# A change to a kernel

A Trainium2 kernel in raw Bass. Each change is traced through the code before it is run; then its result is given, and at the end why.

## The inputs

The reference program's inputs, by name, type and shape:

~~~text
x: float32 [2500, 256]
src: int32 [40000]
dst: int32 [40000]
edge_attr_256: float32 [40000, 256]
L0_gnn_W_l_f: float32 [128, 256]
L0_gnn_b_l_f: float32 [128]
L0_gnn_W_r_f: float32 [128, 256]
L0_gnn_W_l_b: float32 [128, 256]
L0_gnn_b_l_b: float32 [128]
L0_gnn_W_r_b: float32 [128, 256]
L0_gnn_gamma: float32 [256]
L0_gnn_beta: float32 [256]
L0_mix_wq: float32 [256, 256]
L0_mix_wk: float32 [256, 256]
L0_mix_wv: float32 [256, 256]
L0_mix_wo: float32 [256, 256]
L0_mix_bo: float32 [256]
L0_mix_ln_k_g: float32 [64]
L0_mix_ln_k_b: float32 [64]
L0_mix_ln_v_g: float32 [64]
L0_mix_ln_v_b: float32 [64]
L0_ffn_router_w: float32 [8, 256]
L0_ffn_w1: float32 [8, 256, 256]
L0_ffn_b1: float32 [8, 256]
L0_ffn_w2: float32 [8, 256, 256]
L0_ffn_b2: float32 [8, 256]
L1_gnn_W1: float32 [256, 256]
L1_gnn_b1: float32 [256]
L1_gnn_W2: float32 [256, 256]
L1_gnn_b2: float32 [256]
L1_mix_Wqkv: float32 [256, 768]
L1_mix_Wout: float32 [256, 256]
L1_mix_gamma: float32 [256]
L1_ffn_W1: float32 [256, 1024]
L1_ffn_b1: float32 [1024]
L1_ffn_Wg: float32 [1024, 8]
L1_ffn_bg: float32 [8]
L1_ffn_Wd: float32 [8, 1024, 256]
L1_ffn_bd: float32 [8, 256]
~~~

## The kernel

This version passes the check below. Parts that the changes do not touch are left out, as marked.

~~~python
import math
from contextlib import ExitStack, nullcontext
import concourse.bass as bass
from concourse import mybir
F32 = mybir.dt.float32
F16 = mybir.dt.float16
BF16 = mybir.dt.bfloat16
I32 = mybir.dt.int32
I16 = mybir.dt.int16
ALU = mybir.AluOpType
ACT = mybir.ActivationFunctionType
AX = mybir.AxisListType
NODES, DIM, EDGES = 2500, 256, 40000
P = 125
TILES = NODES // P
KB = DIM // 128
CHUNK = 4 * P
CHUNKS = NODES // CHUNK
EDGE_TILES = EDGES // P
BLOCKS, SET_BLOCKS, LANE_BLOCKS = -(-EDGES // 128), 8, 2
LANE, LANES_AT_ONCE = 32, 4
SETS = -(-BLOCKS // SET_BLOCKS)
LANES = SETS * LANES_AT_ONCE
# ... lines 24 to 29 stand in the diff
HEAD0, HEAD1 = DIM // HEADS0, DIM // HEADS1
LN_EPS = 1e-5
STRIP = 25
STRIPS = NODES // STRIP
# ... lines 34 to 39 left out
RECORDS, RECORD = EDGES // ALIGNED + 1, 128 + 128 + ALIGNED
HALF = DIM // 2
# ... lines 42 to 44 left out
def load_rows(engine, out, in_, sem):
    cut = P // 16 * 16
    engine.dma_start(out[:cut], in_[:cut]).then_inc(sem, 16)
    engine.dma_start(out[cut:P], in_[cut:P]).then_inc(sem, 16)
class Chain:
    def __init__(self, sem):
        self.sem, self.n = sem, 0
# ... lines 52 to 60 left out
    def sb(self, name, shape, dtype=F32, scope=None):
        return (scope or self.ctx).enter_context(self.nc.sbuf_tensor(name, shape, dtype))
    def ps(self, name, shape, dtype=F32, scope=None):
        return (scope or self.ctx).enter_context(self.nc.psum_tensor(name, shape, dtype))
    def sem(self, name, recycled=True):
        sem = self.free.pop() if self.free else self.ctx.enter_context(self.nc.semaphore(name))
        if recycled:
            self.used.append(sem)
        return sem
    def retire(self):
        done, self.used = self.used, []
# ... lines 72 to 75 left out
    for sem in semaphores:
# ... lines 77 to 98 left out
def layer_norm(p, c, name, x, xn, xn_T, measured_before=False):
# ... lines 100 to 105 left out
        turned = p.ps(f"{name}_turned", [128, 4, 512], scope=scope)
# ... lines 107 to 156 left out
        self.A, self.ident, self.wide = A, c.ident, wide
        G = self.GROUPS
        sb = lambda name, shape, dtype=F32: p.sb("ek_" + name, shape, dtype, scope)
        sem = lambda name, recycled=True: p.sem("ek_" + name, recycled)
# ... lines 161 to 167 left out
        late = adj[:, TILES - 5:, :].rearrange("p t n -> p (t n)")
# ... lines 169 to 187 left out
        self.places_turned, self.keys_turned_bank, self.turned = places[:, 0:WINDOWS], keys[:, 0:WINDOWS], keys[0:1, 0:P]
# ... lines 189 to 283 left out
def neighbour_sums(p, c, A, made_first, ek, adj, x, xn, xn_T, parts, sums, row_size, w_kv):
    nc = p.nc
    BATCHES, RING = 4, 4
# ... lines 287 to 291 left out
        sb = lambda n, shape, dtype=F32: p.sb(f"nm_{n}", shape, dtype, scope)
        sem = lambda n: p.sem(f"nm_{n}")
# ... lines 294 to 299 left out
        ident = sb("ident", [P, P], F16)
# ... lines 301 to 304 left out
        banks = p.ps("nm_banks", [128, 8, 512], scope=scope)
        acc, turned, total, projected = banks[:P, 0:2], banks[:P, 2:4].bitcast(F16), banks[:, 4:6], banks[:P, 6:8]
# ... lines 307 to 313 left out
        w_loaded, sized, w_turned, w_kept = sem("w_loaded"), sem("sized"), sem("w_turned"), sem("w_kept")
        projected_ready, high_ready, low_ready = sem("projected_ready"), sem("high_ready"), sem("low_ready")
        made, hot_ready, hot_used = sem("made"), sem("hot_ready"), sem("hot_used")
        pool_hot_ready, keys_ready = sem("pool_hot_ready"), sem("keys_ready")
        window_kept, turn_ready, turn_kept = sem("window_kept"), sem("turn_ready"), sem("turn_kept")
# ... lines 319 to 484 left out
                def project(t):
                    pe.wait_ge(copied, t + 1)
                    if t >= 2:
                        pe.wait_ge(low_ready, t - 1)
                    for k in range(KB):
                        last = nc.tensor.matmul(projected[:, t % 2, 0:DIM], xn_T[:, k, t * P:(t + 1) * P], w[:, k, :],
                                                start=(k == 0), stop=(k == KB - 1))
                    last.then_inc(projected_ready, 1)
# ... lines 493 to 590 left out
def general_sums(p, c, A, flag, parts, sums):
    nc = p.nc
    SUB, GROUP, BATCH = 2, 2, 4
    BLOCKS, GROUPS, BATCHES = EDGE_TILES // SUB, TILES // GROUP, TILES // BATCH
    W = HALF + 1
    with ExitStack() as scope:
        sb = lambda n, shape, dtype=F32: p.sb(f"gs_{n}", shape, dtype, scope)
        sem = lambda n: p.sem(f"gs_{n}")
# ... lines 599 to 607 left out
        rows = p.ps("gs_rows", [P, CHUNKS, 512], scope=scope)
        turned = p.ps("gs_turned", [P, 2, 512], F32, scope)
# ... lines 610 to 748 left out
    BANKS = 4
    SIDE = DIM + 1
    with ExitStack() as scope:
        sb = lambda name, shape, dtype=F32: p.sb("la_" + name, shape, dtype, scope)
# ... lines 753 to 768 left out
        projected = p.ps("la_projected", [P, BANKS, 512], scope=scope)
        vk = p.ps("la_vk", [128, KB, 512], scope=scope)
        product = p.ps("la_product", [128, KB, 512], scope=scope)
        sem = lambda n: p.sem("la_" + n)
        loaded, projected_ready, kept, squared, summed = sem("loaded"), sem("projected_ready"), sem("kept"), sem("squared"), sem("summed")
# ... lines 774 to 803 left out
                def project(t):
                    if t >= BANKS:
                        pe.wait_ge(kept, t - BANKS + 1)
                        pe.wait_ge(squared, t - BANKS + 1)
                    for k in range(KB):
                        last = nc.tensor.matmul(projected[:, t % BANKS, :], xn_T[:, k, t * P:(t + 1) * P], w_kv[:, k, :],
                                                start=(k == 0), stop=(k == KB - 1))
                    last.then_inc(projected_ready, 1)
# ... lines 812 to 930 left out
        self.A = A
        self.rows, self.columns = p.sb("sg_w_r", [128, KB, DIM], scope=scope), p.sb("sg_columns", [HALF, 3, 2], scope=scope)
        self.bo = p.sb("sg_bo", [P, DIM], scope=scope)
        self.w_loaded, self.loaded = p.sem("sg_w_loaded", False), p.sem("sg_loaded", False)
# ... lines 935 to 941 left out
    done = p.retire()
    with ExitStack() as scope:
        sb = lambda name, shape, dtype=F32: p.sb("sg_" + name, shape, dtype, scope)
        w_r, columns, bo, w_loaded, loaded = weights.rows, weights.columns, weights.bo, weights.w_loaded, weights.loaded
# ... lines 946 to 951 left out
        turned = p.ps("sg_turned", [HALF, 2, 512], scope=scope)
        mixed = p.ps("sg_mixed", [P, 2, 512], scope=scope)
        back = p.ps("sg_back", [P, 2, 512], scope=scope)
        sem = lambda n: p.sem("sg_" + n)
# ... lines 956 to 1081 left out
        self.A = A
# ... lines 1083 to 1096 left out
        sb = lambda name, shape, dtype=F32: p.sb("el_" + name, shape, dtype, scope)
        sem = lambda name: p.sem("el_" + name)
# ... lines 1099 to 1104 left out
        self.up_i, self.up, self.down = sb("up_i", [TILES, SETS], I32), sb("up", [TILES, SETS]), sb("down", [TILES, SETS])
        self.start_i, self.start, self.end = sb("start_i", [TILES, 1], I32), sb("start", [TILES, 1]), sb("end", [TILES, 1])
        self.limit_i, self.limit = sb("limit_i", [TILES, 1], I32), sb("limit", [TILES, 1])
        self.offset_i, self.offset = sb("offset_i", [128, 1], I32), sb("offset", [128, 1])
        self.first, self.stop, self.spread = sb("first", [TILES, 1]), sb("stop", [TILES, 1]), sb("spread", [TILES, 1])
        self.loaded, self.reduced, self.stored, self.spread_out = sem("loaded"), sem("reduced"), sem("stored"), sem("spread_out")
# ... lines 1111 to 1195 left out
        sb = lambda n, shape, dtype=F32: p.sb(f"{name}_{n}", shape, dtype, scope)
# ... lines 1197 to 1238 left out
    def __init__(self, p, c, scope, name, top, rows=P, before=None, number=None):
        self.nc, self.c, self.top, self.rows = p.nc, c, top, rows
        self.tiles = (top * NODES + EXPERTS * (rows - 1)) // rows
        sb = lambda n, shape, dtype=F32: p.sb(f"{name}_{n}", shape, dtype, scope)
        W = TILES * EXPERTS
        self.width = W
        self.earlier = sb("earlier", [P, P])
# ... lines 1246 to 1251 left out
        self.first = [sb(f"first{i}", [P, EXPERTS]) for i in range(2)]
# ... lines 1253 to 1257 left out
        self.before = p.ps(f"{name}_before", [P, top, W], scope=scope) if before is None else before
# ... lines 1259 to 1324 left out
class Origins:
    def __init__(self, p, scope, name, top, tiles):
        self.nc, self.top, self.tiles = p.nc, top, tiles
        sb = lambda n, shape, dtype=F32: p.sb(f"{name}_{n}", shape, dtype, scope)
# ... lines 1329 to 1338 left out
        self.late = sb("late", [128, tiles])
# ... lines 1340 to 1390 left out
    def scalar_steps(self, act):
        act.wait_ge(self.tiles_hot, 1)
        self.nc.scalar.activation(self.values[:, 0], self.hot_tile[:], ACT.Copy, scale=self.part[:]).then_inc(self.parted, 1)
    def tensor_steps(self, pe, found):
        nc, n = self.nc, self.top * TILES
        pe.wait_ge(self.parted, 2)
        for j in range(n):
            if j % 5 == 0:
# ... lines 1399 to 1405 stand in the diff
    with ExitStack() as scope:
        sb = lambda name, shape, dtype=F32: p.sb("mx_" + name, shape, dtype, scope)
        sem = lambda n, recycled=True: p.sem("mx_" + n, recycled)
        gate = Gate(p, scope, "mg", TOP)
        banks = p.ps("mx_banks", [128, 8, 512], scope=scope)
        by_choice = lambda n: banks[:P, n, 0:TOP * TILES * EXPERTS].rearrange("p (n w) -> p n w", n=TOP)
        way = Dispatch(p, c, scope, "md", TOP, 128, by_choice(1), by_choice(2))
        TILED = way.tiles
# ... lines 1414 to 1424 stand in the diff
        rows = sb("rows", [128, RING, DIM])
        rows_T = sb("rows_T", [128, 2, KB * 128])
# ... lines 1427 to 1433 stand in the diff
        turn_ready, turn_kept, up_ready, pre_ready, hidden_ready = (sem("turn_ready"), sem("turn_kept"), sem("up_ready"),
                                                                    sem("pre_ready"), sem("hidden_ready"))
        back_ready, back_kept, down_ready, result_ready = sem("back_ready"), sem("back_kept"), sem("down_ready"), sem("result_ready")
        written = [sem(f"written{u}", False) for u in range(RESULTS)]
        answered = [[sem(f"answered{n}_{q}") for q in range(CHUNKS)] for n in range(TOP)]
# ... lines 1439 to 1445 stand in the diff
            @block.sync
# ... lines 1447 to 1461 stand in the diff
                sp.wait_ge(stored, 32)
                sp.wait_ge(based, TILES)
                for q in range(CHUNKS):
                    for n in range(TOP):
# ... lines 1466 to 1471 stand in the diff
                way.pool_steps(pool)
                origin.pool_steps(pool)
                for t in range(TILES):
                    nc.gpsimd.tensor_tensor(x[:, t, :], x[:, t, :], xn[:, t, 0:DIM], ALU.add).then_inc(based, 1)
                pool.wait_ge(stored, 32)
                pool.wait_ge(origin.ready, 1)
                for i in range(TILED + RING):
                    if i < TILED:
                        if i >= RING:
                            pool.wait_ge(turn_ready, i - RING + 1)
                        nc.gpsimd.indirect_dma_start(
                            out=rows[:, i % RING, :], out_offset=None, in_=xn_rows, in_offset=bass.IndirectOffsetOnAxis(
                                ap=origin.node[:, i:i + 1].bitcast(mybir.dt.uint32), axis=0)).then_inc(got[i % RING], 16)
                    j = i - RING
                    if j >= 0:
                        pool.wait_ge(result_ready, j + 1)
                        nc.gpsimd.indirect_dma_start(out=answers, out_offset=bass.IndirectOffsetOnAxis(
                            ap=origin.number[:, j:j + 1].bitcast(mybir.dt.uint32), axis=0), in_=result[:, j % RESULTS, :],
                            in_offset=None, bounds_check=TOP * NODES - 1, oob_is_err=False).then_inc(written[j % RESULTS], 16)
            @block.tensor
# ... lines 1492 to 1501 stand in the diff
                    if i >= 2:
                        pe.wait_ge(pre_ready, i - 1)
                    for k in range(KB):
                        last = nc.tensor.matmul(up[:, i % 2, 0:DIM], rows_T[:, i % 2, k * 128:(k + 1) * 128],
                                                w1[:, bass.ds(expert * (KB * DIM) + k * DIM, DIM)], start=(k == 0), stop=(k == KB - 1))
                    last.then_inc(up_ready, 1)
                def turn_back(i):
# ... lines 1509 to 1511 left out
                    for k in range(KB):
                        last = nc.tensor.transpose(back[:, i % 2, k * 128:(k + 1) * 128], hidden[:, i % 2, k * 128:(k + 1) * 128], c.ident[:])
# ... lines 1514 to 1525 stand in the diff
                        for q in range(first, last_chunk):
                            lane = q % 4 * LANE
                            last = nc.tensor.matmul(banks[lane:lane + LANE, 4 + q % 4, 0:CHUNK] if q < 4 else banks[0:LANE, 3, 0:CHUNK],
                                                    router[:, k, :], xn_T[:, k, q * CHUNK:(q + 1) * CHUNK], start=(k == 0), stop=(k == KB - 1))
                            if k == KB - 1:
                                last.then_inc(routed, 1)
                for q in range(CHUNKS):
                    pe.wait_ge(logits_kept, q + 1)
# ... lines 1534 to 1541 stand in the diff
                for i in range(-3, TILED):
                    if i + 3 < TILED:
                        turn(i + 3)
                    if 0 <= i + 2 < TILED:
                        experts[(i + 2) % 3] = owner(pe, i + 2)
                        raise_up(i + 2, experts[(i + 2) % 3])
                    if 0 <= i + 1 < TILED:
# ... lines 1549 to 1554 stand in the diff
                    act.wait_ge(routed, q + 1)
                    lane = q % 4 * LANE
# ... lines 1557 to 1573 stand in the diff
                def then(instruction):
                    chain.tick(instruction)
# ... lines 1576 to 1587 left out
                dve.wait_ge(w_loaded, WEIGHTS * 16)
                experts = {}
                for i in range(-3, TILED):
                    if 0 <= i + 2 < TILED:
# ... lines 1592 to 1596 left out
                        nc.vector.tensor_tensor(hidden[:, m % 2, :], up[:, m % 2, 0:DIM], b1[:, bass.ds(experts[m % 3] * DIM, DIM)],
                                                ALU.add).then_inc(pre_ready, 1)
                    if 0 <= i + 1 < TILED:
# ... lines 1600 to 1603 left out
                        nc.vector.tensor_copy(hidden_T[:, m % 2, :], back[:, m % 2, 0:KB * 128]).then_inc(back_kept, 1)
                    if i >= 0:
# ... lines 1606 to 1612 stand in the diff
                    dve.wait_ge(added, (t + 1) * TOP)
                    nc.vector.bn_stats(c.stats[:, t * 6:(t + 1) * 6], x[:, t, :])
                for t in range(TILES):
                    for n in range(TOP):
# ... lines 1617 to 1619 left out
                        nc.vector.scalar_tensor_tensor(x[:, t, :], answer[n][:, t, :], gate.best[n][:, t:t + 1], x[:, t, :],
                                                       ALU.mult, ALU.add).then_inc(added, 1)
                    if t >= 1:
# ... lines 1623 to 1633 stand in the diff
    with ExitStack() as scope:
        sb = lambda name, shape: p.sb("nf_" + name, shape, scope=scope)
        mean, var, half, std = (sb(n, [P, TILES]) for n in ("mean", "var", "half", "std"))
        rows = sb("rows", [P, TILES, DIM])
        turned = p.ps("nf_turned", [128, BANKS, 512], scope=scope)
        projected = p.ps("nf_projected", [P, BANKS, 512], scope=scope)
        sem = lambda n: p.sem("nf_" + n)
        chain = Chain(sem("chain"))
        var_ready, std_ready, normed, transposed = sem("var_ready"), sem("std_ready"), sem("normed"), sem("transposed")
        copied, ready, kept, stored = sem("copied"), sem("ready"), sem("kept"), sem("stored")
        s = c.stats[:].rearrange("p (t k) -> p k t", k=6)
        with nc.Block() as block:
# ... lines 1646 to 1652 stand in the diff
                              rows[:, q * SIZE:(q + 1) * SIZE, :], stored)
                others.sync(sp)
                clear(sp, done)
                sp.wait_ge(stored, 32 * PARTS)
            @block.vector
            def _(dve):
                def add_bias(t):
                    dve.wait_ge(ready, t + 1)
                    nc.vector.tensor_tensor(rows[:, t, :], projected[:, t % BANKS, 0:DIM], b[:], ALU.add).then_inc(kept, 1)
# ... lines 1662 to 1681 left out
            def _(pe):
                def project(t):
                    pe.wait_ge(copied, t + 1)
                    if t >= BANKS:
                        pe.wait_ge(kept, t - BANKS + 1)
                    for k in range(KB):
                        last = nc.tensor.matmul(projected[:, t % BANKS, 0:DIM], xn_T[:, k, t * P:(t + 1) * P], w[:, k, :],
                                                start=(k == 0), stop=(k == KB - 1))
                    last.then_inc(ready, 1)
# ... lines 1691 to 1711 left out
class Attention:
    KEYS, PEAK, PAIRS_AT, SCALE = TILES // 2, TILES // 2, TILES // 2 + 1, 3 * TILES - 8
# ... lines 1714 to 1718 left out
        self.ident, self.zero = c.ident, c.zero
        self.x, self.xn, self.xn_T, self.in_degree, self.w = x, xn, xn_T, in_degree, w
        sb = lambda name, shape, dtype=F32: p.sb("at_" + name, shape, dtype, scope)
        sem = lambda n: p.sem("at_" + n)
# ... lines 1723 to 1729 left out
        self.bank = p.ps("at_bank", [128, 3, 512], scope=scope)
# ... lines 1731 to 1742 left out
        nc, bank, xn_T, w = self.nc, self.bank, self.xn_T, self.w
# ... lines 1744 to 1767 left out
        n, second = divmod(u - self.PAIRS_AT, 2)
# ... lines 1769 to 1819 left out
        nc, x, xn, bank, w, chain = self.nc, self.x, self.xn, self.bank, self.w, self.chain
# ... lines 1821 to 1837 left out
        t, late = divmod(u - self.PAIRS_AT - 1, 2)
# ... lines 1839 to 1905 left out
    def scalar(self, act, u, h):
        nc, xn, bank = self.nc, self.xn, self.bank
# ... lines 1908 to 1912 left out
        t, late = divmod(u - self.PAIRS_AT - 1, 2)
# ... lines 1914 to 1917 left out
        if 0 <= t < TILES:
# ... lines 1919 to 1927 left out
            if late and h == 0:
                act.wait_ge(self.k_less, t + 1)
                nc.scalar.activation(xn[:, t, 0:DIM], xn[:, t, 0:DIM], ACT.Exp).then_inc(self.k_exped, 1)
# ... lines 1931 to 1937 left out
        if self.OUTS < u <= self.OUTS + TILES // 2 and h == 0:
            for t in (2 * (u - self.OUTS) - 2, 2 * (u - self.OUTS) - 1):
                act.wait_ge(self.out_ready, t + 1)
                act.wait_ge(self.correlated, TILES)
                nc.scalar.activation(xn[:, t, 0:DIM], bank[:P, t % 3, 0:DIM], ACT.Copy).then_inc(self.out_kept, 1)
# ... lines 1943 to 1955 stand in the diff
        gathered = sb("gathered", [128, GATHERED, DIM])
# ... lines 1957 to 1961 left out
        projected = p.ps("em_projected", [128, BANKS, 2, DIM], scope=scope)
        lane_sum = p.ps("em_lane_sum", [128, 512], scope=scope)
        total = p.ps("em_total", [P, 512], scope=scope)
        got = [sem(f"got{u}", False) for u in range(GATHERED)]
        numbered, ordered = sem("numbered"), sem("ordered")
        projected_ready, pre_ready, hidden_ready = sem("projected_ready"), sem("pre_ready"), sem("hidden_ready")
# ... lines 1968 to 1970 left out
        def pair_slots(k):
            at, n = slots(k // SET_PAIRS).start + 2 * (k % SET_PAIRS), len(blocks_of(k))
            return hidden[:, at:at + n, :]
        with nc.Block() as block:
# ... lines 1975 to 1982 stand in the diff
                for n in range(BLOCKS):
                    if n >= GATHERED:
                        pool.wait_ge(pre_ready, (n - GATHERED) // 2 + 1)
                    nc.gpsimd.indirect_dma_start(
                        out=gathered[:, n % GATHERED, :], out_offset=None, in_=table, in_offset=bass.IndirectOffsetOnAxis(
                            ap=lanes.which[:, n:n + 1].bitcast(mybir.dt.uint32), axis=0)).then_inc(got[n % GATHERED], 16)
# ... lines 1989 to 2000 stand in the diff
                def sum_lanes(s):
# ... lines 2002 to 2014 left out
                def sum_tiles(s):
                    for t in tiles_after(s):
                        first = pe.value_load(lanes.firsts[0:1, t, 0:1], min_val=0, max_val=SETS - TILE_SETS)
# ... lines 2018 to 2021 left out
                        for k in range(TILE_SETS):
                            last = nc.tensor.matmul(total[:, 0:DIM], tile_hot[:, t % 2, k, :],
                                                    part[:, bass.ds(first + k, 1), :].rearrange("p a d -> p (a d)"),
                                                    start=(k == 0), stop=(k == TILE_SETS - 1))
# ... lines 2026 to 2032 stand in the diff
                        sum_lanes(s - 1)
# ... lines 2034 to 2041 left out
            def _(dve):
                def tile_hots(s):
                    for t in tiles_after(s):
                        first = dve.value_load(lanes.firsts[0:1, t, 0:1], min_val=0, max_val=SETS - TILE_SETS)
# ... lines 2046 to 2055 left out
                for s in range(SETS):
                    if s >= 2:
                        dve.wait_ge(lane_summed, s - 1)
                    at = slice(s * LANES_AT_ONCE, (s + 1) * LANES_AT_ONCE)
                    nc.vector.tensor_tensor(hot[:, s % 2], order[:, 0:LANE].unsqueeze(1).broadcast_to([128, SET_BLOCKS, LANE]),
                                            lanes.place[:, at, :].rearrange("p l b -> p (l b)").unsqueeze(2)
                                            .broadcast_to([128, SET_BLOCKS, LANE]), ALU.is_equal).then_inc(hot_ready, 1)
# ... lines 2063 to 2073 stand in the diff
                    if s >= 1:
# ... lines 2075 to 2077 left out
            def _(act):
                def keep_lanes(s):
                    act.wait_ge(lane_summed, s + 1)
                    nc.scalar.activation(part[:, s, :], lane_sum[:, 0:DIM], ACT.Copy).then_inc(lane_kept, 1)
                def keep_tiles(s):
                    for t in tiles_after(s):
                        act.wait_ge(tile_summed, t + 1)
                        nc.scalar.activation(hidden_sum[:, t, :], total[:, 0:DIM], ACT.Copy).then_inc(tile_kept, 1)
# ... lines 2086 to 2100 left out
def general_messages(p, c, A, lanes, w1, table, hidden_sum):
    nc = p.nc
    with ExitStack() as scope:
        sb = lambda name, shape, dtype=F32: p.sb("gm_" + name, shape, dtype, scope)
        sem = lambda n: p.sem("gm_" + n)
        order = sb("order", [128, NODES], I16)
        attr = sb("attr", [128, SET_BLOCKS * DIM])
        which = sb("which", [128, 1], I32)
        gathered, hidden = sb("gathered", [128, DIM]), sb("hidden", [128, DIM])
        hot = sb("hot", [128, TILES, P])
        projected = p.ps("gm_projected", [128, 512], scope=scope)
        total = p.ps("gm_total", [P, 4, 512], scope=scope)
        made, loaded, copied, passed, got = sem("made"), sem("loaded"), sem("copied"), sem("passed"), sem("got")
        projected_ready, pre_ready, hidden_ready = sem("projected_ready"), sem("pre_ready"), sem("hidden_ready")
# ... lines 2115 to 2189 left out
    done = p.retire()
# ... lines 2191 to 2193 left out
        turned = p.ps("ms_turned", [128, 2, 512], scope=scope)
# ... lines 2195 to 2240 left out
class EdgeWeights:
    LOADS = 5
    def __init__(self, p, A, scope):
        self.A = A
        self.qkv, self.out = p.sb("at_w", [128, KB, 3 * DIM], scope=scope), p.sb("at_w_out", [128, KB, DIM], scope=scope)
        self.second = p.sb("em_w2", [128, KB, DIM], scope=scope)
        self.b2, self.gamma = p.sb("em_b2", [P, DIM], scope=scope), p.sb("at_gamma", [P, DIM], scope=scope)
        self.loaded = p.sem("at_loaded")
    def sync(self, sp):
        A, by_block = self.A, lambda a: a.rearrange("(k p) n -> p k n", p=128)
        sp.dma_start(self.qkv[:], by_block(A["Wqkv"])).then_inc(self.loaded, 16)
        sp.dma_start(self.out[:], by_block(A["Wout"])).then_inc(self.loaded, 16)
# ... lines 2253 to 2259 stand in the diff
        hidden_sum = p.sb("hidden_sum", [P, TILES, DIM], scope=scope)
        w = EdgeWeights(p, A, scope)
# ... lines 2262 to 2271 stand in the diff
    nc = p.nc
    HB = HIDDEN // 128
    RECORD = HIDDEN + DIM + 1
    STAGES, RING, RESULTS, HALVES = 4, 6, 4, 2 * TILES
    LAST = TILES - 4
    with ExitStack() as scope:
# ... lines 2278 to 2280 left out
        banks = p.ps("oe_banks", [128, 8, 512], scope=scope)
# ... lines 2282 to 2286 left out
        up, down, gated_bank = banks[:, 0:2], banks[:, 0:2], banks[:, 2]
        logits = banks[:P, 3, 0:TILES * EXPERTS].rearrange("p (t e) -> p t e", e=EXPERTS)
        turned = banks[:, 4:8]
        table = nc.dram_tensor("oe_table", [NODES, RECORD], F32).ap()
        w1 = sb("w1", [128, KB, HIDDEN])
        wg = sb("wg", [128, HB, LANE])
        fold = sb("fold", [128, EXPERTS])
        b1 = sb("b1", [128, HB])
# ... lines 2295 to 2297 left out
        logits_T = sb("logits_T", [128, 2, CHUNK])
        result = sb("result", [128, RESULTS, DIM])
        xn_T = xn_T_flat[:].rearrange("p (k n) -> p k n", k=KB)
        rows = hidden[:, 0:RING * RECORD].rearrange("p (u d) -> p u d", d=RECORD)
        rows_T = xn_T_flat[:, 0:4 * HIDDEN].rearrange("p (u n) -> p u n", n=HIDDEN)
# ... lines 2303 to 2526 left out
def gps_layers(nc, A, out, upto=99):
    with ExitStack() as ctx:
# ... lines 2529 to 2532 left out
        xn_T_flat, xn_T = xn_T, xn_T[:].rearrange("p (k n) -> p k n", k=KB)
# ... lines 2534 to 2543 left out
        done = p.sem("done")
# ... lines 2545 to 2549 left out
def graph_layers(p, c, A, state, x, xn, xn_T, graph, upto):
    nc = p.nc
    made_first = Constants(p, c)
    in_degree = p.sb("in_degree", [P, TILES], scope=graph)
    lanes = EdgeLanes(p, A, graph)
    with ExitStack() as layer0:
# ... lines 2556 to 2568 left out
        if upto >= 1:
            linear_attention(p, c, A, x, xn_T, mixer, reloaded, lanes, w_kv, own)
            sage_and_mix(p, c, x, xn_T, sums, row_size, in_degree, mixer, reloaded, lanes, own)
    if upto >= 2:
# ... lines 2573 to 2581 stand in the diff
    keep = lambda a: np.ascontiguousarray(np.asarray(a))
    longer = lambda name, n, fill: np.concatenate([keep(i[name]), np.full(n - EDGES, fill, keep(i[name]).dtype)])
    attr = np.concatenate([keep(i["edge_attr_256"]), np.zeros((BLOCKS * 128 - EDGES, DIM), np.float32)])
# ... lines 2585 to 2627 left out
~~~

## The check

Each version is built for the chip and then run in the instruction-level simulator with its race detector on. The run must end, and the outputs must be finite and agree with the reference within bounds. A version can fail by a data race, a semaphore race, a deadlock, NaN or inf, wrong values, a read of memory that it has not written, or a refusal by the build. The simulator fills memory that was never written with NaN and refuses most reads of bytes that still belong to an earlier tile. The race detector takes semaphore waits and drains, with what follows from them, as order. Queue order serves between TensorE's matmuls and transposes, except in the row-tile case below; on another engine it does not order a compute instruction's write after an earlier compute instruction's read, whatever the distance. It also counts as data races, when nothing orders them, two engines on one PSUM bank and 32-partition quadrant, reads included; two matmuls from different row tiles of one tiling mode into one bank and quadrant; and two Pool instructions in which different Q7 cores both read or both write the same 16 partitions, the cores being counted from each operand's start partition. A wait on an engine's compute instruction covers its earlier compute instructions. Most reads of SBUF or PSUM bytes last written under another tensor's name are refused, padding included.

## Change 1, to the kernel above

~~~diff
--- before.py
+++ after.py
@@ -24,6 +24,7 @@
 TILE_SETS, LAST_SET = 4, 3
 ATTR_RING = 8
 PAIRS, SET_PAIRS = -(-BLOCKS // 2), SET_BLOCKS // 2
+EARLY = [6 * i + 2 for i in range(26)]
 HEADS0, HEADS1, EXPERTS, HIDDEN = 4, 8, 8, 1024
 ROW = 2 * DIM + 3
 SHARE, NUMBER = 2 * DIM + 1, 2 * DIM + 2
@@ -1399,7 +1400,7 @@
                 pe.wait_ge(self.rows_hot, j // 5 + 1)
             last = nc.tensor.matmul(found, self.hot_row[:, j, :], self.values[:, :, j, :], start=(j == 0), stop=(j == n - 1))
         last.then_inc(self.found, 1)
-def mixture(p, c, A, state, x, xn, xn_T, first_w, first_b):
+def mixture(p, c, A, state, x, xn, xn_T, first_w, first_b, early):
     nc = p.nc
     TOP, RING, RESULTS = 2, 6, 4
     done = p.retire()
@@ -1414,11 +1415,10 @@
         origin = Origins(p, scope, "mo", TOP, TILED)
         found = banks[:, 3, 0:2 * TILED].rearrange("p (k t) -> p k t", k=2)
         logits = banks[:P, 0, 0:TILES * EXPERTS].rearrange("p (t e) -> p t e", e=EXPERTS)
-        turned, up, back, down = banks[:, 0:2], banks[:, 2:4], banks[:, 4:6], banks[:, 6:8]
+        turned, up, back, down = banks[:, 0], banks[:, 1:3], banks[:, 3:5], banks[:, 5]
         xn_rows = nc.dram_tensor("mx_xn_rows", [NODES, DIM], F32).ap()
         answers = nc.dram_tensor("mx_answers", [TOP * NODES, DIM], F32).ap()
         router = sb("router", [128, KB, LANE])
-        logits_T = sb("logits_T", [EXPERTS, NODES])
         w1 = sb("w1", [128, EXPERTS * KB * DIM])
         w2 = sb("w2", [128, EXPERTS * KB * DIM])
         b1, b2 = sb("b1", [128, EXPERTS * DIM]), sb("b2", [128, EXPERTS * DIM])
@@ -1427,7 +1427,16 @@
         hidden = sb("hidden", [128, 2, DIM])
         hidden_T = sb("hidden_T", [128, 2, KB * 128])
         result = sb("result", [128, RESULTS, DIM])
-        answer = [xn[:, :, 0:DIM], sb("answer", [P, TILES, DIM])[:]]
+        second = sb("answer", [P, TILES, DIM])
+        answer = [xn[:, :, 0:DIM], second[:]]
+        logits_T = second[0:EXPERTS].rearrange("p t d -> p (t d)")[:, 0:NODES]
+        ATTRS, KEPT = 4, 2
+        BEFORE, COUNTED, FOUND, LOOPED = 3, 10, 12, 23
+        pair_attr, pair_row = sb("pair_attr", [128, ATTRS, 2 * DIM]), sb("pair_row", [128, KEPT, 2, DIM])
+        pair_loaded = [sem(f"pair_loaded{u}") for u in range(ATTRS)]
+        pair_stored = [sem(f"pair_stored{u}") for u in range(KEPT)]
+        first_loaded, pair_ready, pair_kept = sem("first_loaded"), sem("pair_ready"), sem("pair_kept")
+        pair_bank = lambda i: banks[:, 6 + i % 2, :].rearrange("p (n d) -> p n d", n=2)
         cleared, router_loaded, w_loaded, stored = sem("cleared"), sem("router_loaded"), sem("w_loaded"), sem("stored")
         routed, logits_kept, logits_ready, based = sem("routed"), sem("logits_kept"), sem("logits_ready"), sem("based")
         got = [sem(f"got{u}", False) for u in range(RING)]
@@ -1439,7 +1448,7 @@
         added = sem("added")
         by_block = lambda a: a.rearrange("(k p) n -> p k n", p=128)
         by_expert = lambda a: a.rearrange("e n -> (e n)").partition_broadcast(128)
-        WEIGHTS = 2 * EXPERTS + 4
+        WEIGHTS = 2 * EXPERTS + 3
         def owner(engine, i):
             return engine.value_load(way.owner[0:1, i:i + 1], min_val=0, max_val=EXPERTS - 1)
         with nc.Block() as block:
@@ -1447,15 +1456,33 @@
             def _(sp):
                 sp.wait_ge(cleared, 1)
                 sp.dma_start(router[:, :, 0:EXPERTS], by_block(A["router_T"])).then_inc(router_loaded, 16)
-                load_rows(sp, xn_rows.rearrange("(t p) d -> p t d", p=P), xn[:, :, 0:DIM], stored)
-                for e in range(EXPERTS):
+                def load_pair(i):
+                    if i < len(EARLY):
+                        if i >= ATTRS:
+                            sp.wait_ge(pair_ready, i - ATTRS + 1)
+                        s, j = EARLY[i] // SET_PAIRS, EARLY[i] % SET_PAIRS
+                        sp.dma_start(pair_attr[:, i % ATTRS, :], A["edge_attr_sets"][s][:, j * 2 * DIM:(j + 1) * 2 * DIM]).then_inc(pair_loaded[i % ATTRS], 16)
+                def store_pair(i):
+                    sp.wait_ge(pair_kept, i + 1)
+                    sp.dma_start(early[i], pair_row[:, i % KEPT].rearrange("p n d -> p (n d)")).then_inc(pair_stored[i % KEPT], 16)
+                def load_expert(e):
                     mine = slice(e * KB * DIM, (e + 1) * KB * DIM)
                     sp.dma_start(w1[:, mine].rearrange("p (k n) -> p k n", k=KB), by_block(A["ffn0_w1"][e])).then_inc(w_loaded, 16)
                     sp.dma_start(w2[:, mine].rearrange("p (k n) -> p k n", k=KB), by_block(A["ffn0_w2"][e])).then_inc(w_loaded, 16)
+                sp.dma_start(first_w[:], by_block(A["gnn1_W1"])).then_inc(first_loaded, 16)
+                for i in range(ATTRS):
+                    load_pair(i)
+                load_rows(sp, xn_rows.rearrange("(t p) d -> p t d", p=P), xn[:, :, 0:DIM], stored)
+                for e in range(EXPERTS // 2):
+                    load_expert(e)
                 sp.dma_start(b1[:], by_expert(A["ffn0_b1"])).then_inc(w_loaded, 16)
                 sp.dma_start(b2[:], by_expert(A["ffn0_b2"])).then_inc(w_loaded, 16)
-                sp.dma_start(first_w[:], by_block(A["gnn1_W1"])).then_inc(w_loaded, 16)
                 sp.dma_start(first_b[:], A["gnn1_b1"].partition_broadcast(P)).then_inc(w_loaded, 16)
+                for i in range(LOOPED):
+                    load_pair(i + ATTRS)
+                    store_pair(i)
+                    if i < EXPERTS // 2:
+                        load_expert(EXPERTS // 2 + i)
                 clear(sp, done)
                 for u in range(RESULTS):
                     sp.wait_ge(written[u], len(range(u, TILED, RESULTS)) * 16)
@@ -1466,6 +1493,10 @@
                         load_rows(sp, answer[n][:, q * 4:(q + 1) * 4, :],
                                   answers[n * NODES + q * CHUNK:n * NODES + (q + 1) * CHUNK, :]
                                   .rearrange("(t p) d -> p t d", p=P), answered[n][q])
+                for i in range(LOOPED, len(EARLY)):
+                    store_pair(i)
+                for u in range(KEPT):
+                    sp.wait_ge(pair_stored[u], 16 * (len(EARLY) // KEPT))
             @block.gpsimd
             def _(pool):
                 gate.pool_steps(pool)
@@ -1492,10 +1523,10 @@
             def _(pe):
                 def turn(i):
                     pe.wait_ge(got[i % RING], 16 * (i // RING + 1))
-                    if i >= 2:
-                        pe.wait_ge(turn_kept, i - 1)
+                    if i >= 1:
+                        pe.wait_ge(turn_kept, i)
                     for k in range(KB):
-                        last = nc.tensor.transpose(turned[:, i % 2, k * 128:(k + 1) * 128], rows[:, i % RING, k * 128:(k + 1) * 128], c.ident[:])
+                        last = nc.tensor.transpose(turned[:, k * 128:(k + 1) * 128], rows[:, i % RING, k * 128:(k + 1) * 128], c.ident[:])
                     last.then_inc(turn_ready, 1)
                 def raise_up(i, expert):
                     pe.wait_ge(turn_kept, i + 1)
@@ -1514,12 +1545,26 @@
                     last.then_inc(back_ready, 1)
                 def bring_down(i, expert):
                     pe.wait_ge(back_kept, i + 1)
-                    if i >= 2:
-                        pe.wait_ge(result_ready, i - 1)
+                    if i >= 1:
+                        pe.wait_ge(result_ready, i)
                     for k in range(KB):
-                        last = nc.tensor.matmul(down[:, i % 2, 0:DIM], hidden_T[:, i % 2, k * 128:(k + 1) * 128],
+                        last = nc.tensor.matmul(down[:, 0:DIM], hidden_T[:, i % 2, k * 128:(k + 1) * 128],
                                                 w2[:, bass.ds(expert * (KB * DIM) + k * DIM, DIM)], start=(k == 0), stop=(k == KB - 1))
                     last.then_inc(down_ready, 1)
+                def project_block(i, n):
+                    if n == 0:
+                        pe.wait_ge(pair_loaded[i % ATTRS], 16 * (i // ATTRS + 1))
+                        if i >= 2:
+                            pe.wait_ge(pair_kept, i - 1)
+                    for f in range(KB):
+                        last = nc.tensor.matmul(pair_bank(i)[:, n, :], pair_attr[:, i % ATTRS, (n * KB + f) * 128:(n * KB + f + 1) * 128],
+                                                first_w[:, f, :], start=(f == 0), stop=(f == KB - 1))
+                    if n == 1:
+                        last.then_inc(pair_ready, 1)
+                def project_pairs(first, end):
+                    for i in range(first, end):
+                        for n in range(2):
+                            project_block(i, n)
                 pe.wait_ge(router_loaded, 16)
                 for first, last_chunk in ((0, 4), (4, CHUNKS)):
                     for k in range(KB):
@@ -1534,8 +1579,12 @@
                     for t in range(q * 4, (q + 1) * 4):
                         last = nc.tensor.transpose(logits[:, t, :], logits_T[:, t * P:(t + 1) * P], c.ident[:EXPERTS, :EXPERTS])
                     last.then_inc(logits_ready, 1)
+                pe.wait_ge(first_loaded, 16)
+                project_pairs(0, BEFORE)
                 way.tensor_steps(pe, gate)
+                project_pairs(BEFORE, COUNTED)
                 origin.tensor_steps(pe, found)
+                project_pairs(COUNTED, FOUND)
                 pe.wait_ge(origin.ready, 1)
                 pe.wait_ge(w_loaded, WEIGHTS * 16)
                 experts = {}
@@ -1549,6 +1598,9 @@
                         turn_back(i + 1)
                     if i >= 0:
                         bring_down(i, experts[i % 3])
+                    if i % 2 == 1 and 0 < i < 4 * (LOOPED - FOUND):
+                        project_block(FOUND + i // 4, i // 2 % 2)
+                project_pairs(LOOPED, len(EARLY))
             @block.scalar
             def _(act):
                 for q in range(CHUNKS):
@@ -1557,17 +1609,30 @@
                     nc.scalar.activation(logits_T[:, q * CHUNK:(q + 1) * CHUNK],
                                          banks[lane:lane + EXPERTS, 4 + q % 4, 0:CHUNK] if q < 4 else banks[0:EXPERTS, 3, 0:CHUNK],
                                          ACT.Copy).then_inc(logits_kept, 1)
+                def keep_pair(i):
+                    act.wait_ge(pair_ready, i + 1)
+                    if i >= KEPT:
+                        act.wait_ge(pair_stored[i % KEPT], 16 * (i // KEPT))
+                    nc.scalar.activation(pair_row[:, i % KEPT], pair_bank(i), ACT.Copy).then_inc(pair_kept, 1)
                 gate.scalar_steps(act)
+                for i in range(COUNTED - 1):
+                    keep_pair(i)
                 origin.scalar_steps(act)
+                for i in range(COUNTED - 1, FOUND):
+                    keep_pair(i)
                 for i in range(-3, TILED):
                     if i + 3 < TILED:
                         if i + 3 >= 2:
                             act.wait_ge(up_ready, i + 2)
                         act.wait_ge(turn_ready, i + 4)
-                        nc.scalar.activation(rows_T[:, (i + 3) % 2, :], turned[:, (i + 3) % 2, 0:KB * 128], ACT.Copy).then_inc(turn_kept, 1)
+                        nc.scalar.activation(rows_T[:, (i + 3) % 2, :], turned[:, 0:KB * 128], ACT.Copy).then_inc(turn_kept, 1)
                     if 0 <= i + 2 < TILED:
                         act.wait_ge(pre_ready, i + 3)
                         nc.scalar.activation(hidden[:, i % 2, :], hidden[:, i % 2, :], ACT.Gelu).then_inc(hidden_ready, 1)
+                    if i % 4 == 0 and 0 < i <= 4 * (LOOPED - FOUND):
+                        keep_pair(FOUND + i // 4 - 1)
+                for i in range(LOOPED, len(EARLY)):
+                    keep_pair(i)
             @block.vector
             def _(dve):
                 chain = Chain(sem("chain"))
@@ -1606,7 +1671,7 @@
                         dve.wait_ge(down_ready, i + 1)
                         if i >= RESULTS:
                             dve.wait_ge(written[i % RESULTS], 16 * (i // RESULTS))
-                        nc.vector.tensor_tensor(result[:, i % RESULTS, :], down[:, i % 2, 0:DIM], b2[:, bass.ds(experts[i % 3] * DIM, DIM)],
+                        nc.vector.tensor_tensor(result[:, i % RESULTS, :], down[:, 0:DIM], b2[:, bass.ds(experts[i % 3] * DIM, DIM)],
                                                 ALU.add).then_inc(result_ready, 1)
                 dve.wait_ge(based, TILES)
                 def measure(t):
@@ -1623,11 +1688,14 @@
                         measure(t - 1)
                 measure(TILES - 1)
     p.reuse(done)
-def load_attributes(sp, A, attr, attr_loaded, k):
+def load_attributes(sp, A, early, attr, attr_loaded, k):
+    if k in EARLY:
+        sp.dma_start(attr[:, k % ATTR_RING, :], early[EARLY.index(k)]).then_inc(attr_loaded[k % ATTR_RING], 16)
+        return
     s, j = k // SET_PAIRS, k % SET_PAIRS
     source = A["edge_attr_sets"][s][:, j * 2 * DIM:(j + 1) * 2 * DIM] if s < SETS - 1 else A["edge_attr_tail"]
     sp.dma_start(attr[:, k % ATTR_RING, 0:2 * DIM if s < SETS - 1 else DIM], source).then_inc(attr_loaded[k % ATTR_RING], 16)
-def normalise_to_first(p, c, A, x, xn, xn_T, w, b, attr, attr_loaded, table, others, done):
+def normalise_to_first(p, c, A, x, xn, xn_T, w, b, early, attr, attr_loaded, table, others, done):
     nc = p.nc
     BANKS, PARTS = 4, 5
     SIZE = TILES // PARTS
@@ -1646,7 +1714,7 @@
             @block.sync
             def _(sp):
                 for k in range(ATTR_RING):
-                    load_attributes(sp, A, attr, attr_loaded, k)
+                    load_attributes(sp, A, early, attr, attr_loaded, k)
                 for q in range(PARTS):
                     sp.wait_ge(kept, (q + 1) * SIZE)
                     load_rows(sp, table[q * SIZE * P:(q + 1) * SIZE * P, :].rearrange("(t p) d -> p t d", p=P),
@@ -1943,13 +2011,14 @@
         if u == self.NORM and h == 1:
             act.wait_ge(self.var_ready, 1)
             nc.scalar.activation(self.std[:], self.var[:], ACT.Sqrt).then_inc(self.std_ready, 1)
-def edge_messages(p, c, A, lanes, w1, attr, attr_loaded, table, hidden_sum, attention):
+def edge_messages(p, c, A, lanes, w1, early, attr, attr_loaded, table, hidden_sum, attention):
     nc = p.nc
     GATHERED, HIDDEN_RING, BANKS = 12, 2, 3
     pairs_of = lambda s: range(s * SET_PAIRS, min((s + 1) * SET_PAIRS, PAIRS))
     blocks_of = lambda k: range(2 * k, min(2 * k + 2, BLOCKS))
     last_set = lambda t: min(SETS - 1, 2 * t + LAST_SET)
     tiles_after = lambda s: [t for t in range(TILES) if last_set(t) == s]
+    late = [k for k in range(PAIRS) if k not in EARLY]
     with ExitStack() as scope:
         sb = lambda name, shape, dtype=F32: p.sb("em_" + name, shape, dtype, scope)
         sem = lambda n, recycled=True: p.sem("em_" + n, recycled)
@@ -1975,8 +2044,11 @@
             @block.sync
             def _(sp):
                 for k in range(ATTR_RING, PAIRS):
-                    sp.wait_ge(projected_ready, k - ATTR_RING + 1)
-                    load_attributes(sp, A, attr, attr_loaded, k)
+                    if k - ATTR_RING in EARLY:
+                        sp.wait_ge(pre_ready, k - ATTR_RING + 1)
+                    else:
+                        sp.wait_ge(projected_ready, late.index(k - ATTR_RING) + 1)
+                    load_attributes(sp, A, early, attr, attr_loaded, k)
             @block.gpsimd
             def _(pool):
                 nc.gpsimd.iota(order_i[:], [[1, P]], base=0, channel_multiplier=0).then_inc(numbered, 1)
@@ -1989,12 +2061,13 @@
             @block.tensor
             def _(pe):
                 def project(k):
+                    m = late.index(k)
                     pe.wait_ge(attr_loaded[k % ATTR_RING], (k // ATTR_RING + 1) * 16)
-                    if k >= BANKS:
-                        pe.wait_ge(pre_ready, k - BANKS + 1)
+                    if m >= BANKS:
+                        pe.wait_ge(pre_ready, late[m - BANKS] + 1)
                     for n in blocks_of(k):
                         for f in range(KB):
-                            last = nc.tensor.matmul(projected[:, k % BANKS, n % 2, :],
+                            last = nc.tensor.matmul(projected[:, m % BANKS, n % 2, :],
                                                     attr[:, k % ATTR_RING, (n % 2 * KB + f) * 128:(n % 2 * KB + f + 1) * 128], w1[:, f, :],
                                                     start=(f == 0), stop=(f == KB - 1))
                     last.then_inc(projected_ready, 1)
@@ -2026,7 +2099,8 @@
                         last.then_inc(tile_summed, 1)
                 for s in range(SETS):
                     for k in pairs_of(s):
-                        project(k)
+                        if k not in EARLY:
+                            project(k)
                         if k % SET_PAIRS == 1:
                             attention.tensor(pe, 2 * s)
                     if s >= 1:
@@ -2063,11 +2137,16 @@
                     for k in pairs_of(s):
                         if s >= HIDDEN_RING and k == pairs_of(s)[0]:
                             dve.wait_ge(lane_summed, s - HIDDEN_RING + 1)
-                        dve.wait_ge(projected_ready, k + 1)
+                        width, at = len(blocks_of(k)), 2 * k % GATHERED
+                        if k in EARLY:
+                            dve.wait_ge(attr_loaded[k % ATTR_RING], (k // ATTR_RING + 1) * 16)
+                            rows = attr[:, k % ATTR_RING, :].rearrange("p (n d) -> p n d", n=2)
+                        else:
+                            dve.wait_ge(projected_ready, late.index(k) + 1)
+                            rows = projected[:, late.index(k) % BANKS, 0:width, :]
                         for n in blocks_of(k):
                             dve.wait_ge(got[n % GATHERED], 16 * (n // GATHERED + 1))
-                        width, at = len(blocks_of(k)), 2 * k % GATHERED
-                        nc.vector.tensor_tensor(pair_slots(k), projected[:, k % BANKS, 0:width, :], gathered[:, at:at + width, :],
+                        nc.vector.tensor_tensor(pair_slots(k), rows, gathered[:, at:at + width, :],
                                                 ALU.add).then_inc(pre_ready, 1)
                         if s < SETS - 1:
                             attention.vector(dve, k // 2, k % 2)
@@ -2253,7 +2332,7 @@
         sp.dma_start(self.second[:], by_block(A["gnn1_W2"])).then_inc(self.loaded, 16)
         sp.dma_start(self.b2[:], A["gnn1_b2"].partition_broadcast(P)).then_inc(self.loaded, 16)
         sp.dma_start(self.gamma[:], A["mix1_gamma"].partition_broadcast(P)).then_inc(self.loaded, 16)
-def layer1(p, c, A, x, xn, xn_T, lanes, in_degree, w1, b1):
+def layer1(p, c, A, x, xn, xn_T, lanes, in_degree, w1, b1, early):
     table = p.nc.dram_tensor("edge_table", [NODES, DIM], F32).ap()
     done = p.retire()
     with ExitStack() as scope:
@@ -2262,10 +2341,10 @@
         with ExitStack() as edges:
             attr = p.sb("em_attr", [128, ATTR_RING, 2 * DIM], scope=edges)
             attr_loaded = [p.sem(f"em_attr_loaded{u}") for u in range(ATTR_RING)]
-            normalise_to_first(p, c, A, x, xn, xn_T, w1, b1, attr, attr_loaded, table, w, done)
+            normalise_to_first(p, c, A, x, xn, xn_T, w1, b1, early, attr, attr_loaded, table, w, done)
             p.reuse(done)
             attention = Attention(p, c, x, xn, xn_T, in_degree, w, edges)
-            edge_messages(p, c, A, lanes, w1, attr, attr_loaded, table, hidden_sum, attention)
+            edge_messages(p, c, A, lanes, w1, early, attr, attr_loaded, table, hidden_sum, attention)
         general_messages(p, c, A, lanes, w1, table, hidden_sum)
         node_messages(p, c, x, hidden_sum, w)
 def one_expert(p, c, A, state, xn_T_flat, out):
@@ -2573,9 +2652,10 @@
         layer_norm(p, c, "ln1", x, xn, xn_T, measured_before=True)
         first_w = p.sb("em_w1", [128, KB, DIM], scope=graph)
         first_b = p.sb("em_b1", [P, DIM], scope=graph)
-        mixture(p, c, A, state, x, xn, xn_T, first_w, first_b)
+        early = nc.dram_tensor("em_early", [len(EARLY), 128, 2 * DIM], F32).ap()
+        mixture(p, c, A, state, x, xn, xn_T, first_w, first_b, early)
     if upto >= 3:
-        layer1(p, c, A, x, xn, xn_T, lanes, in_degree, first_w, first_b)
+        layer1(p, c, A, x, xn, xn_T, lanes, in_degree, first_w, first_b, early)
 def laid_out(i):
     import numpy as np
     turn = lambda a: np.ascontiguousarray(np.asarray(a).T)
~~~

### Trace

1. Hunks in order.
- `EARLY = [6*i+2]`: 26 pairs, 2 to 152.
- `mixture` takes `early`.
- PSUM: `turned` bank 0, `up` 1-2, `back` 3-4, `down` 5; banks 6-7 become `pair_bank`.
- `logits_T` becomes a view of `second` (the `answer` tile); new `pair_attr` [128,4,512], `pair_row` [128,2,2,256]; semaphores `pair_loaded`, `pair_stored`, `first_loaded`, `pair_ready`, `pair_kept`.
- `WEIGHTS` 20 to 19.
- SP: pair loads and stores; experts 4-7 load inside the pair loop.
- PE: `turn` and `bring_down` single-banked; `project_block` added.
- ACT: `keep_pair`; reads `turned` unindexed.
- DVE: reads `down[:, 0:DIM]`.
- `load_attributes` and `edge_messages`: early pairs come from `early` and skip the matmul.
- Arguments passed through; DRAM `em_early`.

2. Constants. BLOCKS = 313, PAIRS = 157, SET_PAIRS = 4, SETS = 40. TILED = (5000 + 8·127)//128 = 47. Pair 152 has s = 38 < 39, so every early pair is a full 512 columns. Increments of `w_loaded`: 16 expert DMAs, `b1`, `b2`, `first_b` = 19, equal to `WEIGHTS`. `first_w` moves to `first_loaded`, which PE waits on before `project_pairs(0, BEFORE)`.

3. SBUF space in `mixture`. Removed: `logits_T`, 10000 bytes per partition. Added: 8192 + 4096 = 12288. Net growth 2288 bytes; the total cannot be formed from the printed lines.

4. Loop ranges. PE in the expert loop: odd i below 44; i=1 gives (12,0), i=3 (12,1), i=43 (22,1). ACT keeps pair 12 at i=4 and pair 22 at i=44, both below 47. Pairs 23-25 follow both loops. All 26 are projected and kept once, in order, so `pair_ready` and `pair_kept` count pair numbers.

5. Can SP, PE and ACT wait in a circle? SP trip i waits `pair_ready >= i+1` (load i+4), then `pair_kept >= i+1` (store i). PE pair i needs load i, issued on trip i-4, and keep i-2. ACT keep i needs store i-2. Experts 4-7 load on trips 0-3, which need keeps 0-3 only. PE runs pairs 0-2, `way.tensor_steps`, pairs 3-9. ACT keeps 0-8, then `origin.scalar_steps`; PE pair 9 needs keep 7, then waits `parted >= 2`, which ACT gives after keep 8. Pairs 10 and 11 need keeps 8 and 9, and keep 9 follows the origin step. In the loop, pair 13 at i=5 needs keep 11; pair 14 at i=9 needs keep 12 (ACT i=4, needing PE i=3). Loads 23-25 go out on trips 19-21; trip 22 skips load 26. Keep 23 needs store 21, keep 24 store 22. Keep 25 needs store 23, issued after the answers load, which waits on `written`; that needs DVE results, whose ACT inputs precede the tail keeps. The chain has no cycle. The final wait is 16·13 on each `pair_stored`, matching 13 stores per slot.

6. Pair semaphores and slots. Load i+4 into slot i%4 follows `pair_ready >= i+1`, which PE raises after its wait on load i: one DMA in flight per semaphore, and the slot's readers are done. Store i+2 follows keep i+2, which waited `pair_stored[i%2] >= 16*((i+2)//2)`, store i complete. `pair_bank(i)` rewrite waits `pair_kept >= i-1`, keep i-2. Two groups in one bank run in sequence, each with its own `start`, and no accumulation into block 0's columns follows the second clear, so block 0 keeps its data.

7. First use of banks 6 and 7. Router chunks 2 and 3 lie there; ACT reads them, and PE waits `logits_kept >= q+1` up to 5 before pair 0. Those reads are covered.

8. New bank homes against old readers.
- Bank 0 holds `logits`, read in the gate steps; `turn(0)` follows `origin.ready`, the same position as before, as `turned[0]` was bank 0. The gate lines are left out.
- Banks 1-2 hold `by_choice(1)`, `by_choice(2)`; `raise_up(0)` now writes bank 1 one call after `turn(0)`, behind `origin.ready`. Bank 2 was `up[0]` and bank 1 was written by `turn(1)` behind only that wait and `got`, so an order by that point had to exist already; the `Dispatch` readers themselves are left out.
- Bank 3 holds `found`; `turn_back(0)` writes it at i=-1, after `pe.wait_ge(origin.ready, 1)` and after waits that pass through DVE's `pre_ready`, which DVE raises after its origin steps.
- Banks 4-5: router reads covered by `logits_kept`.

9. Single `turned`. `turn(i)` waits `turn_kept >= i`, ACT's copy of i-1. ACT copy of m = i+3 waits `up_ready >= m-1` and `turn_ready >= m+1`. PE raises `up_ready` to m-1 with `raise_up(m-2)`, two trips earlier. `turn(0)` at i=-3, copy 0, `turn(1)` at i=-2: each finds its count. Single `down`: `bring_down(i)` waits `result_ready >= i`, DVE's read of i-1; DVE waits `down_ready >= i+1`. DVE trip i-1 needs `down_ready >= i`, earlier PE work and, from trip `RESULTS` on, a count of `written`. Both directions are ordered.

10. `logits_T` inside `second`. Shape [8, 5120] cut to 2500 columns. ACT writes it before PE reads, under the same tensor. The later overwrite is SP's `answers` load, after waits on `written`, which follow `result_ready`, `down_ready` and so PE's earlier transposes and ACT's copies. Transitive order holds. The load fills all 125 partitions before DVE reads `answer[1]`.

11. `early` in DRAM. Written by `store_pair`, completed by SP's last waits, read by SP in `normalise_to_first` (pair 2) and `edge_messages`. Same queue, after the wait. The layout n,d matches the `(n d)` view on the reader; `first_w` is the `w1` of `edge_messages`, so values equal the former projection.

12. `edge_messages` ring. Slot reload k after late pair k-8: `projected_ready >= late.index+1`, the count of late projections. After early pair k-8: `pre_ready >= k-7`, DVE's read; for k=10, `pre_ready >= 3`. Bank reuse: late = 0,1,3,4,5; m=3 (k=4) waits `pre_ready >= 1`; m=5 (k=6) waits `late[2]+1 = 4`, the read of pair 3 in bank 2. Correct. DVE's `attr_loaded` wait for k=2 is 16; the next increment (k=10) waits on that DVE add. For late k the next increment follows PE's wait. PE skips value 16 on slot 2 and waits 32 for k=10; the next load, k=18, follows its `projected_ready`. No ambiguous wait.

13. Did a skipped `project(k)` carry waits for neighbours? `attention.tensor` at k%4==1 runs on odd k, never early. PE loses some `pre_ready` waits, so it may run further ahead of DVE; `sum_lanes` and the attention steps are left out and carry their own semaphores by name (`hidden_ready`, `hot_ready`). The add with two SBUF inputs has both starting at partition 0, so in the same quadrant, as the Trainium skill's page "VectorE: DVE Perf Modes" asks against a hang. PSUM reads are fp32.

14. Weighing. No fault was followed to a failure. The riskiest new accesses are the rewrite of `pair_bank(i)`, closed by `pe.wait_ge(pair_kept, i - 1)`, and the `answers` load over `logits_T`, closed through `written`. Open risks are the 2288 bytes of growth, the number of semaphores (nine more), and left-out gate and attention lines. The version is expected to pass.

Verdict before the run: it passes the check (chance of passing: 77 in 100).

### Result

The version passed the check. It also gave the right result on a Trainium2 chip.

## Why change 1 passed

A near version failed with a data race:

~~~text
PsumBankConflict: PSUM bank conflict (core 0): DVE READ(mx_banks) and the earlier PE WRITE(mx_banks) both use PSUM bank 4, partitions 0-31, and nothing orders them: the earlier instruction is PE instruction #3023 and engine DVE is only synchronized with PE instructions through #3019.
Prior Instruction I-8267 :  PE Matmult out=[dt.float32@mx_banks_set+2304:[[4096, 128], [1, 256]]] in=[dt.float32@em_w1_set+256:[[512, 128], [1, 256]], dt.float32@mx_pair_attr_set+128:[[2048, 128], [1, 128]]] start_tensor_calc=False stop_tensor_calc=True tile_size=(128, 128) tile_position=(0, 0) 
[cut]
~~~

From that version to this one (the hunks that bear on the fault; 2 others are left out):

~~~diff
--- before.py
+++ after.py
@@ -1416,5 +1416,5 @@
         found = banks[:, 3, 0:2 * TILED].rearrange("p (k t) -> p k t", k=2)
         logits = banks[:P, 0, 0:TILES * EXPERTS].rearrange("p (t e) -> p t e", e=EXPERTS)
-        turned, up, back, down = banks[:, 0:2], banks[:, 2:4], banks[:, 4:6], banks[:, 6:8]
+        turned, up, back, down = banks[:, 0], banks[:, 1:3], banks[:, 3:5], banks[:, 5]
         xn_rows = nc.dram_tensor("mx_xn_rows", [NODES, DIM], F32).ap()
         answers = nc.dram_tensor("mx_answers", [TOP * NODES, DIM], F32).ap()
@@ -1437,5 +1437,5 @@
         pair_stored = [sem(f"pair_stored{u}") for u in range(KEPT)]
         first_loaded, pair_ready, pair_kept = sem("first_loaded"), sem("pair_ready"), sem("pair_kept")
-        pair_bank = lambda i: banks[:, 4 + 2 * (i % 2):6 + 2 * (i % 2), DIM:2 * DIM]
+        pair_bank = lambda i: banks[:, 6 + i % 2, :].rearrange("p (n d) -> p n d", n=2)
         cleared, router_loaded, w_loaded, stored = sem("cleared"), sem("router_loaded"), sem("w_loaded"), sem("stored")
         routed, logits_kept, logits_ready, based = sem("routed"), sem("logits_kept"), sem("logits_ready"), sem("based")
@@ -1524,8 +1524,8 @@
                 def turn(i):
                     pe.wait_ge(got[i % RING], 16 * (i // RING + 1))
-                    if i >= 2:
-                        pe.wait_ge(turn_kept, i - 1)
+                    if i >= 1:
+                        pe.wait_ge(turn_kept, i)
                     for k in range(KB):
-                        last = nc.tensor.transpose(turned[:, i % 2, k * 128:(k + 1) * 128], rows[:, i % RING, k * 128:(k + 1) * 128], c.ident[:])
+                        last = nc.tensor.transpose(turned[:, k * 128:(k + 1) * 128], rows[:, i % RING, k * 128:(k + 1) * 128], c.ident[:])
                     last.then_inc(turn_ready, 1)
                 def raise_up(i, expert):
@@ -1546,8 +1546,8 @@
                 def bring_down(i, expert):
                     pe.wait_ge(back_kept, i + 1)
-                    if i >= 2:
-                        pe.wait_ge(result_ready, i - 1)
+                    if i >= 1:
+                        pe.wait_ge(result_ready, i)
                     for k in range(KB):
-                        last = nc.tensor.matmul(down[:, i % 2, 0:DIM], hidden_T[:, i % 2, k * 128:(k + 1) * 128],
+                        last = nc.tensor.matmul(down[:, 0:DIM], hidden_T[:, i % 2, k * 128:(k + 1) * 128],
                                                 w2[:, bass.ds(expert * (KB * DIM) + k * DIM, DIM)], start=(k == 0), stop=(k == KB - 1))
                     last.then_inc(down_ready, 1)
~~~

The weak spot is `project_block` running on TensorE inside the expert loop while VectorE reads `back` and `down` from PSUM. No semaphore orders the pair matmuls with all of those reads, so they may not share a bank. `pair_bank = lambda i: banks[:, 6 + i % 2, :]` together with `banks[:, 0], banks[:, 1:3], banks[:, 3:5], banks[:, 5]` keeps banks 6 and 7 out of the expert pipeline. Their rewrite waits `pe.wait_ge(pair_kept, i - 1)`. Freeing two banks leaves `turned` and `down` one each, which `pe.wait_ge(turn_kept, i)` and `pe.wait_ge(result_ready, i)` guard; a version without those tighter waits was not run.

The near version put the pairs in columns `DIM:2 * DIM` of banks 4 to 7, beside `back` and `down`. I-8267 reads `mx_pair_attr` and writes at offset 2304 = 4·512 + 256: bank 4, upper half. The DVE read is likely the `tensor_copy` of `back[:, m % 2, 0:KB * 128]`, columns 0 to 255. The message gives the rule: same bank and partitions, nothing ordering them. The Trainium skill, "PSUM — Partial Sum Buffer", agrees that two engines on one bank and quadrant collide even on disjoint columns. The same copy stands in the passing kernel, where TensorE's only writes to `back`'s banks during the loop were its transposes.

The trace in hindsight. The forecast was right. Step 1's bank map decided it, with steps 6, 7 and 9 closing the waits; no step said outright that banks 6-7 have no VectorE reader in the loop.

Step 8, "one call after `turn(0)`": `turn(1)` comes between, at i=-2. Step 8, "only that wait and `got`": the `w_loaded` wait precedes too. Step 9, "two trips earlier": `raise_up(m-2)` runs at i=m-4, one trip before `turn(m)` at i=m-3. Step 5, "which ACT gives": the printed `origin.scalar_steps` adds only one to `parted`; the other of the two counts comes from lines left out.

Step 8 rested on left-out gate, `Dispatch` and origin lines and on the old order; step 13 on left-out attention lines. The pass settles these, the 2288 bytes and the nine semaphores.

To carry over. When extra matmuls are interleaved into a pipelined loop, map PSUM by bank and quadrant, not by column: an unused half of a bank that another engine reads is not free without a wait. Where banks are freed by single-buffering, check that the reuse wait moves up to the previous trip's read.
